# A change to a kernel

A Trainium2 kernel in raw Bass. Each change is traced through the code before it is run; then its result is given, and at the end why.

## The inputs

The reference program's inputs, by name, type and shape:

~~~text
x: float32 [8, 128, 512]
itok_B_0_7: int32 [8]
itok_B_0_2: int32 [8]
L0_cond_W: float32 [512, 512]
L0_cond_Wr: float32 [8, 512]
L0_cond_A: float32 [8, 16, 512]
L0_cond_B: float32 [8, 512, 16]
L0_attn_in_proj_w: float32 [18560, 512]
L0_attn_conv_w: float32 [10240, 1, 4]
L0_attn_conv_b: float32 [10240]
L0_attn_dt_bias: float32 [128]
L0_attn_A_log: float32 [128]
L0_attn_D: float32 [128]
L0_attn_norm_weight: float32 [8192]
L0_attn_out_proj_w: float32 [512, 8192]
L0_cond2_W: float32 [512, 512]
L0_cond2_lora_A: float32 [5, 512, 32]
L0_cond2_lora_B_w: float32 [512, 32]
L0_ffn_rmsnorm_weight: float32 [512]
L0_ffn_Wg: float32 [1376, 512]
L0_ffn_Wu: float32 [1376, 512]
L0_ffn_Wd: float32 [512, 1376]
~~~

## The kernel

This version passes the check below. Parts that the changes do not touch are left out, as marked.

~~~python
import concourse.bass as bass
from concourse import mybir
from contextlib import ExitStack
F32 = mybir.dt.float32
F32R = mybir.dt.float32r
BF16 = mybir.dt.bfloat16
I32 = mybir.dt.int32
ALU = mybir.AluOpType
ACT = mybir.ActivationFunctionType
AX = mybir.AxisListType
P = 128
NB, SEQ, DM = 8, 128, 512
TOK = NB * SEQ
HALF = TOK // 2
KT = DM // P
NH, HP = 128, 64
NG, NS = 8, 128
INTER = NH * HP
CT = INTER // P
GT = CT // NG
TAPS = 4
PAD = TAPS - 1
NCONV = 2 * NG + CT
NW = 1 + 2 * NG + 2 * CT
NE, RC = 8, 16
NL, RL = 5, 32
FF = 1376
FT = (FF + P - 1) // P
FP = FT * P
FR = FF - (FT - 1) * P
GU = 4 * (NG - 2)
DT = DM // P
CHUNKS = [(0, 512), (512, 512), (1024, FF - 1024)]
QMAX = 127.0
ROUND = 12582912.0
ROUTE_DIFF = 15
# ... lines 37 to 43 stand in the diff
def cut(start, size):
    return slice(start, start + size) if isinstance(start, int) else bass.ds(start, size)
def need(eng, sem, count):
    if isinstance(count, int) and count <= 0:
        return
    eng.wait_ge(sem, count)
def build(nc, x_tok, x_t, lang_ids, label_ids, cond_wt, cond_rt, cond_at, cond_bt, in_w, conv_w, conv_b,
          dt_bias, a_log, d_col, norm_col, out_wt, cond2_wt, lora_at, lora_bt, rms_w, w_gate_up, w_down, out):
    ctx = ExitStack()
    with ctx:
        place = [(nc.sbuf_base + 63) // 64 * 64]
        def room(nbytes):
            at = place[0]
            place[0] += (nbytes + 31) // 32 * 32
            assert place[0] <= nc.sbuf_usable_end, place[0]
            return at
        def sb(name, shape, dt, at=None):
            size = 2 if dt == BF16 else 4
            for n in shape[1:]:
                size *= n
            return nc.alloc_sbuf_tensor_at(name, shape, dt, offset=room(size) if at is None else at)
        def sem(name):
            return ctx.enter_context(nc.semaphore(name))
        ident = sb("ident", [P, P], F32)
        keep_ge = sb("keep_ge", [P, SEQ], F32)
        keep_gt = sb("keep_gt", [P, HALF], BF16)
# ... lines 70 to 74 left out
        dcol = sb("dcol", [P, CT], F32)
        ncol = sb("ncol", [P, CT], F32)
# ... lines 77 to 88 left out
        h_hi = sb("h_hi", [P, KT, TOK], F32R)
        h_lo = sb("h_lo", [P, KT, TOK], F32R)
        dts = sb("dts", [P, NB, NH], F32)
        rows = sb("rows", [3 * 2 * GT, TOK], BF16)
        rows_next = sb("rows_next", [3 * 2 * GT, TOK], BF16, at_gu)
        at_xg = room(4 * GT * TOK)
        xg = sb("xg", [P, GT, TOK], F32, at_xg)
        at_xh = place[0]
        xh = [sb(f"xh{i}", [P, GT // 2, P], F32R) for i in range(2)]
        xl = [sb(f"xl{i}", [P, GT // 2, P], F32R) for i in range(2)]
        at_wo = place[0]
        wo_hi = sb("wo_hi", [P, GT // 2, DM], F32R)
        wo_lo = sb("wo_lo", [P, GT // 2, DM], F32R)
        wo_raw = [sb(f"wo_raw{i}", [P, DM], F32) for i in range(2)]
        at_wraw = place[0]
        w_raw = [sb(f"w_raw{i}", [P, KT, P], F32) for i in range(2)]
        w_hi = [sb(f"w_hi{i}", [P, KT, P], F32R) for i in range(2)]
        w_lo = [sb(f"w_lo{i}", [P, KT, P], F32R) for i in range(2)]
        pre0 = sb("pre0", [P, NB, PAD + SEQ], F32)
        cv0 = sb("cv0", [P, TOK], F32)
        hs = [sb(f"hs{i}", [P, TOK], F32) for i in range(2)]
        at_gate = room(4 * TOK)
        gate = sb("gate", [P, TOK], F32, at_gate)
        X = sb("X", [P, NB, P], F32)
        at_lm = room(8 * TOK)
# ... lines 114 to 120 stand in the diff
        cv = [cv0, sb("cv1", [P, TOK], F32, at_gate)]
        xT = sb("xT", [P, KT, TOK], F32, at_xg)
        cwt = sb("cwt", [P, KT, DM], F32, at_xg + 4 * KT * TOK)
        cat_ = sb("cat", [P, KT, P], F32, at_xg + 4 * KT * (TOK + DM))
        cbt = sb("cbt", [P, DM], F32, at_xg + 4 * KT * (TOK + DM + P))
        crt = sb("crt", [P, KT, NE], F32, at_xg + 4 * KT * (TOK + DM + P) + 4 * DM)
        gexp = sb("gexp", [P, NB, NE, RC], F32, at_wo)
        gts = sb("gts", [P, TOK], F32, at_wo + 4 * TOK)
        Hg = sb("Hg", [P, TOK], F32, at_wo + 8 * TOK)
# ... lines 130 to 138 left out
        au, ex, lg, u = (sb(n, [P, TOK], F32, at_xg + 4 * TOK * i) for i, n in enumerate(["au", "ex", "lg", "u"]))
        one_e, back, inv, zero = (sb(n, [P, TOK], F32, at_xg + 4 * TOK * (4 + i))
                                  for i, n in enumerate(["one_e", "back", "inv", "zero"]))
        sp = sb("sp", [P, TOK], F32, at_lm)
        xa = sb("xa", [P, TOK], F32, at_lm + 4 * TOK)
        parts = sb("parts", [P, 3, TOK], BF16, at_wo)
        hpar = sb("hpar", [P, 4], F32, at_s + 4 * NB * 14)
        wd_raw = sb("wd_raw", [P, FP], F32, at_xg)
        wd_q = sb("wd_q", [P, FP], BF16, at_wo + 6 * TOK)
        wd_t = sb("wd_t", [P, FT, P], BF16, at_wo + 6 * TOK + 2 * FP)
# ... lines 149 to 161 left out
        rms_s = fb("rms_s", [P, DM], F32)
        c2wt = fb("c2wt", [P, KT, DM], F32)
        lat = fb("lat", [P, KT, NL * RL], F32)
        lbt = fb("lbt", [RL, DM], F32)
        assert at_f[0] <= main_from + 4 * (NG * TOK + 2 * KT * TOK)
        at_f[0] = at_wraw
# ... lines 168 to 170 left out
        low = fb("low", [P, RL], F32)
# ... lines 172 to 180 left out
        q2 = fb("q2", [P, FP], BF16)
        q2t = fb("q2t", [P, FT, P], BF16)
        of = fb("of", [P, DM], F32)
        assert at_f[0] <= nc.sbuf_usable_end
        gu_dram = nc.dram_tensor("gu_dram", [P, GU, KT, P], BF16).ap()
        wd_dram = nc.dram_tensor("wd_dram", [P, FT, DM], BF16).ap()
        ws_dram = nc.dram_tensor("ws_dram", [GU + DT, P], F32).ap()
        seg_rows = nc.dram_tensor("seg_rows", [3, NH, TOK], BF16).ap()
        psA = ctx.enter_context(nc.psum_tensor("psA", [P, TOK], F32))
        psB = ctx.enter_context(nc.psum_tensor("psB", [P, TOK], F32))
        psC = ctx.enter_context(nc.psum_tensor("psC", [P, TOK], F32))
# ... lines 192 to 198 stand in the diff
        wo_loaded = [sem("wo_loaded0"), sem("wo_loaded1")]
        rows_loaded, rows_kept, seg_stored = sem("rows_loaded"), sem("rows_kept"), sem("seg_stored")
        consts = sem("consts")
        dve_consts = sem("dve_consts")
        logits_done, route = sem("logits_done"), sem("route")
        route_exp, gexp_done = sem("route_exp"), sem("gexp_done")
        low_done, gt_done, gt_copied, hg_done = sem("low_done"), sem("gt_done"), sem("gt_copied"), sem("hg_done")
        h_done, h_hi_done, h_lo_done = sem("h_done"), sem("h_hi_done"), sem("h_lo_done")
        dt_done, dt_act, dt_dve, dtT_done, dts_done = (sem("dt_done"), sem("dt_act"), sem("dt_dve"), sem("dtT_done"),
# ... lines 208 to 213 left out
        xt_ready, x_done, gate_ready, gate_done = sem("xt_ready"), sem("x_done"), sem("gate_ready"), sem("gate_done")
        y_ready, y_done, xg_done, sq_steps = sem("y_ready"), sem("y_done"), sem("xg_done"), sem("sq_steps")
        ssq_ready, var_done, rms_done = sem("ssq_ready"), sem("var_done"), sem("rms_done")
        wo_scaled, wo_hi_done, wo_lo_done = sem("wo_scaled"), sem("wo_hi_done"), sem("wo_lo_done")
        xh_done, xl_done, o_ready, acc_done = sem("xh_done"), sem("xl_done"), sem("o_ready"), sem("acc_done")
        stored = sem("stored")
        wd_loaded, wd_steps, wdt_ready, wdt_done = (sem("wd_loaded"), sem("wd_steps"), sem("wdt_ready"),
                                                    sem("wdt_done"))
        turned_stored = sem("turned_stored")
# ... lines 223 to 229 stand in the diff
        norm_steps, q1t_ready, q1t_done = sem("norm_steps"), sem("q1t_ready"), sem("q1t_done")
        gu_ready, chunk_scaled, silu_done, prod_done = (sem("gu_ready"), sem("chunk_scaled"), sem("silu_done"),
                                                        sem("prod_done"))
        low_steps, h_steps, h_rounded, out_steps = sem("low_steps"), sem("h_steps"), sem("h_rounded"), sem("out_steps")
        q2t_ready, q2t_done, down_ready = sem("q2t_ready"), sem("q2t_done"), sem("down_ready")
        block = ctx.enter_context(nc.Block())
        @block.sync
        def _(sp_):
            def load_w(w, slot):
                need(sp_, w_lo_done, w - 1)
                sp_.dma_start(w_raw[slot][:], in_w[cut(w, 1)].rearrange("a p k c -> (a p) k c")).then_inc(w_loaded[slot], 16)
            def load_wo(v, slot):
                need(sp_, wo_lo_done, v - 1)
                sp_.dma_start(wo_raw[slot][:], out_wt[cut(v * P, P)]).then_inc(wo_loaded[slot], 16)
# ... lines 244 to 251 left out
            sp_.dma_start(idi[:], lang_ids.rearrange("(a n) -> a n", a=1).to_broadcast([P, NB])).then_inc(cond_loaded, 16)
# ... lines 253 to 255 left out
            sp_.dma_start(lab_i[:], label_ids.rearrange("(a n) -> a n", a=1).to_broadcast([P, NB])).then_inc(par_loaded, 16)
# ... lines 257 to 289 left out
            def group(g, first, last):
                for c in range(GT):
# ... lines 292 to 304 left out
                    if not first or c >= 3:
                        load_wo(n - 3, (c + 1) % 2)
# ... lines 307 to 310 left out
                        need(sp_, gut_done, i + 1)
                        sp_.dma_start(gu_dram[:, cut(i, 1), :, :].rearrange("p a k c -> p (a k) c"), gu_t[:]
                                      ).then_inc(turned_stored, 16)
                    if not last or 23 + 2 * n < NW:
                        load_w(23 + 2 * n, 1)
                if last:
                    sp_.wait_ge(gu_steps, WQ * GU)
                    sp_.dma_start(ws_dram.rearrange("t p -> p t"), ws[:], allow_slow_non_contiguous=True).then_inc(ws_stored, 16)
            group(0, True, False)
# ... lines 320 to 336 stand in the diff
            for k in range(KT):
                sp_.dma_start(guT[:, k, :].rearrange("p (t c) -> p t c", c=P), gu_dram[:, 0:2 * FT, k, :]
                              ).then_inc(ffn_loaded, 16)
            sp_.dma_start(wdT[:], wd_dram).then_inc(ffn_loaded, 16)
            with sp_.Fori(0, NB) as t:
                sp_.wait_ge(out_steps, 2 * t + 2)
                sp_.dma_start(out[cut(t, 1)].rearrange("b s d -> (b s) d"),
                              acc[:, cut(t, 1), :].rearrange("p a d -> p (a d)")).then_inc(stored, 16)
            sp_.wait_ge(stored, 16 * NB)
        @block.gpsimd
        def _(pool):
# ... lines 348 to 368 left out
            def out_low(v, i, high=wo_hi, low=wo_lo):
                need(pool, wo_hi_done, v + 1)
                nc.gpsimd.tensor_tensor(low[:, i, :], wo_raw[i % 2][:], high[:, i, :].bitcast(F32),
                                        ALU.subtract).then_inc(wo_lo_done, 1)
            def group(g, first, last):
                for c in range(GT + (1 if last else 0)):
# ... lines 375 to 377 left out
                    if not (first and c == 0):
                        tile, base = (c - 1) % GT, (2 * GT - 1) * (g if c else g - 1)
                        need(pool, xg_done, n)
# ... lines 381 to 388 left out
                    if c == GT:
                        pool.wait_ge(gate_ready, CT)
                        out_low(CT - 4, 0, wo_hi2, wo_lo2)
                        out_low(CT - 3, 1, wo_hi2, wo_lo2)
# ... lines 393 to 405 left out
            for i in range(2, 4):
                out_low(CT - 4 + i, i, wo_hi2, wo_lo2)
# ... lines 408 to 413 left out
        def _(act):
# ... lines 415 to 429 left out
            for half, ps in enumerate((psX, psO)):
                act.wait_ge(gt_done, half + 1)
                nc.scalar.activation(gts[:, half * HALF:(half + 1) * HALF], ps[:], ACT.Copy).then_inc(gt_copied, 1)
            for o, ps in enumerate((psB, psC, psA, psB)):
# ... lines 434 to 438 left out
            nc.scalar.activation(au[:], psA[:], ACT.Abs, bias=hpar[:, 0:1]).then_inc(dt_act, 1)
# ... lines 440 to 442 left out
            act.wait_ge(dve_consts, 2)
            nc.scalar.activation(lg[:], ex[:], ACT.Ln, bias=ones[:, 0:1]).then_inc(dt_act, 1)
            split_w(0, 1)
            def rounding(x, q, inv_, steps, first, rounded, at, part):
# ... lines 447 to 449 left out
                else:
                    need(act, rounded, at + 1)
# ... lines 452 to 478 left out
            def scan_ahead():
                keep_rows(0)
                conv_in(2 * NG, 0, psA, 2)
# ... lines 482 to 486 left out
            def out_scaled(v, slot):
                need(act, wo_loaded[slot], 8 * (v - slot) + 16)
                nc.scalar.activation(wo_raw[slot][:], wo_raw[slot][:], ACT.Copy, scale=ncol[:, cut(v, 1)]).then_inc(wo_scaled, 1)
            def out_high(v, slot, i, to=wo_hi):
                need(act, wo_scaled, v + 1)
                if to is wo_hi:
                    need(act, o_ready, 2 * (v - i))
                nc.scalar.activation(to[:, i, :], wo_raw[slot][:], ACT.Copy).then_inc(wo_hi_done, 1)
# ... lines 495 to 499 left out
            def xg_high(gp, half, t, close=False):
                need(act, xg_done, GT * gp + 4 + 4 * half)
                u_ = 2 * NB * gp + NB * half + t
                if t >= 2 or close:
                    need(act, o_ready, u_ - 1)
                nc.scalar.activation(xh[t % 2][:], xg[:, 4 * half:4 * half + 4, t * P:(t + 1) * P],
                                     ACT.Copy).then_inc(xh_done, 1)
            def group(g, first, last):
                for c in range(GT):
# ... lines 509 to 512 left out
                    if not tail:
                        conv_in(2 * NG + 1 + n, 0, psA, 1)
                        if not last or 20 + 2 * n < NW:
                            split_w(0, 10 + n)
                    if burst is not None:
                        xg_high(g - 1, burst, 0)
                        xg_high(g - 1, burst, 1)
# ... lines 520 to 525 left out
                    if burst is not None:
                        xg_high(g - 1, burst, 2)
                    if not tail:
                        q = 2 * NG + 1 + n
                        need(act, conv_taps, PAD * (q + 1))
                        need(act, xg_done, n)
                        nc.scalar.activation(hs[(c + 1) % 2][:], cv[0][:], ACT.Silu).then_inc(conv_done, 1)
                    if burst is not None:
                        xg_high(g - 1, burst, 3)
                    need(act, gate_ready, n + 1)
                    need(act, xg_done, n)
                    nc.scalar.activation(gate[:], psB[:], ACT.Silu).then_inc(gate_done, 1)
                    if not first or c >= 4:
                        out_scaled(n - 4, c % 2)
# ... lines 540 to 542 left out
                        gu_round(4 * (g - 1) + turn, 1)
                    if not last or 21 + 2 * n < NW:
                        split_w(1, 10 + n)
                    if burst is not None:
                        for t in range(4, NB):
                            xg_high(g - 1, burst, t)
                    if not first or c >= 4:
                        out_high(n - 4, c % 2, c % 4)
            group(0, True, False)
# ... lines 552 to 565 stand in the diff
                need(act, x1t_ready, t + 1)
                if not isinstance(t, int) or t:
                    need(act, x2_ready, t)
                nc.scalar.activation(x1t[:].rearrange("p k c -> p (k c)"), psX[:], ACT.Copy).then_inc(x1t_done, 1)
            def low_turned(t):
                need(act, lowt_ready, t + 1)
                nc.scalar.activation(lowt[:], psO[0:RL, 256:256 + P], ACT.Copy, scale=0.5).then_inc(lowt_done, 1)
            def mean_squared(t):
                need(act, x2_ready, t + 1)
                nc.scalar.activation(sqx[:], psC[:, 0:DM], ACT.Square, accum_out=fst[:, 0:1]).then_inc(ssqf_done, 1)
# ... lines 576 to 578 left out
            def ffn(t):
                adapt, norm = not isinstance(t, int) or t + 2 < NB, not isinstance(t, int) or t + 1 < NB
                if norm:
                    norm_round(t + 1)
                if adapt:
                    x_turned(t + 2)
                for i, (a, m) in enumerate(CHUNKS):
                    need(act, chunk_scaled, 6 * t + 2 * i + 1)
                    nc.scalar.activation(gs[:, a:a + m], gs[:, a:a + m], ACT.Silu).then_inc(silu_done, 1)
                if adapt and (not isinstance(t, int) or t + 3 < NB):
                    copy_x(t + 3)
                for part in range(2):
# ... lines 591 to 606 stand in the diff
                ffn(t)
            for t in range(NB - 3, NB):
                ffn(t)
        @block.vector
        def _(dve):
            V = nc.vector
            V.memset(ones[:], 1.0).then_inc(dve_consts, 1)
            for i in range(2):
                last = V.memset(pre[i][:, :, 0:PAD], 0.0)
            last.then_inc(dve_consts, 1)
            dve.wait_ge(consts, 7)
            V.tensor_tensor(pick[:], ident[0:48, 0:16], ident[0:48, 16:32], ALU.add).then_inc(dve_consts, 1)
            for b in range(HALF // SEQ):
                last = V.tensor_tensor(keep_gt[:, b * SEQ:(b + 1) * SEQ], keep_ge[:], ident[:], ALU.subtract)
            last.then_inc(dve_consts, 1)
            dve.wait_ge(dve_consts, 4)
            V.tensor_tensor(pick[:], pick[:], ident[0:48, 32:48], ALU.add).then_inc(dve_consts, 1)
            V.tensor_copy(ident_b[:], ident[:]).then_inc(dve_consts, 1)
# ... lines 625 to 630 left out
            wide = lambda a: a.unsqueeze(2).to_broadcast([P, NB, NE])
            over = lambda a: a.unsqueeze(1).to_broadcast([P, NB, NE])
# ... lines 633 to 636 left out
            step(V.scalar_tensor_tensor(S["logit"][:], S["eq"][:], 5.0,
                                        psX[:, 0:NB * NE].rearrange("p (b e) -> p b e", b=NB), ALU.mult, ALU.add))
# ... lines 639 to 648 left out
            assert count[0] == ROUTE_DIFF
# ... lines 650 to 658 left out
            V.tensor_copy(gexp[:].rearrange("p b e r -> p (b e) r"),
                          S["gate1"][:].rearrange("p b e -> p (b e)").unsqueeze(2).to_broadcast([P, NB * NE, RC])
                          ).then_inc(gexp_done, 1)
            dve.wait_ge(low_done, 1)
            for half in range(2):
                dve.wait_ge(gt_copied, half + 1)
                V.tensor_tensor(Hg[:, half * HALF:(half + 1) * HALF], psA[:, half * HALF:(half + 1) * HALF],
                                gts[:, half * HALF:(half + 1) * HALF], ALU.mult).then_inc(hg_done, 1)
            for o, ps in enumerate((psB, psC, psA, psB)):
# ... lines 668 to 714 left out
            V.tensor_scalar(u[:], psA[:], hpar[:, 0:1], 0.0, ALU.add, ALU.max).then_inc(dt_dve, 1)
# ... lines 716 to 728 left out
            def mask_g(g):
                need(dve, g_ready, g + 1)
                V.tensor_tensor(G[:, cut(g, 1), :, :].rearrange("p a b l -> p (a b) l"),
                                psC[:].rearrange("p (b l) -> p b l", b=NB),
                                keep_ge[:].unsqueeze(1).to_broadcast([P, NB, SEQ]), ALU.mult).then_inc(g_done, 1)
# ... lines 734 to 737 left out
            def dt_turned():
                for half, ps in enumerate((psX, psO)):
# ... lines 740 to 754 left out
            def wd_turned(m):
                for i, (ps, a, b) in enumerate(((psX, 0, 8), (psO, 8, FT))):
# ... lines 757 to 773 left out
            last.then_inc(dve_consts, 1)
# ... lines 775 to 780 left out
            def finish(m, tile):
                need(dve, y_ready, m + 1)
                V.scalar_tensor_tensor(hs[tile % 2][:], hs[tile % 2][:], dcol[:, cut(m, 1)], psC[:], ALU.mult,
                                       ALU.add).then_inc(y_done, 1)
                need(dve, y_done, m + 1)
                need(dve, gate_done, m + 1)
                V.tensor_tensor(xg[:, tile, :], hs[tile % 2][:], gate[:], ALU.mult).then_inc(xg_done, 1)
            def scan(n, k):
                need(dve, seg_ready, 4 * n + k + 1)
                need(dve, y_ready, n)
                V.tensor_tensor_scan(LM[:, k // 2, (k % 2) * HALF:(k % 2 + 1) * HALF], psX[:], keep_gt[:], 0.0,
                                     ALU.add, ALU.mult).then_inc(scan_done, 1)
            def xg_low(gp, half, t):
                u_ = 2 * NB * gp + NB * half + t
                need(dve, xh_done, u_ + 1)
                V.tensor_tensor(xl[t % 2][:], xg[:, 4 * half:4 * half + 4, t * P:(t + 1) * P],
                                xh[t % 2][:].bitcast(F32), ALU.subtract).then_inc(xl_done, 1)
            def add_out(gp, half, t, ps):
                u_ = 2 * NB * gp + NB * half + t
                need(dve, rms_done, gp + 1)
                need(dve, o_ready, u_ + 1)
                V.scalar_tensor_tensor(acc[:, t, :], ps, r_col[:, 2 * NB + t:2 * NB + t + 1], acc[:, t, :],
                                       ALU.mult, ALU.add).then_inc(acc_done, 1)
            def decay_times_g(n, c, k):
                need(dve, decay_done, 2 * n + k // 2 + 1)
                part = LM[:, k // 2, (k % 2) * HALF:(k % 2 + 1) * HALF]
# ... lines 807 to 810 left out
            def variance(gp):
                need(dve, ssq_ready, gp + 1)
                V.tensor_scalar(r_col[:, 0:NB], psO[:, 0:NB], 1.0 / (GT * P), 1e-5, ALU.mult, ALU.add).then_inc(var_done, 1)
            def drain_burst(gp, half):
                for t in range(NB):
                    add_out(gp, half, t, (psX, psO)[t % 2][:])
                    if t + 2 < NB:
                        xg_low(gp, half, t + 2)
            def group(g, first, last):
                for c in range(GT):
# ... lines 821 to 824 left out
                    if not (first and c == 0):
                        finish(n - 1, (c - 1) % GT)
# ... lines 827 to 832 left out
                    V.tensor_tensor(X[:].rearrange("p b (j c) -> p b j c", j=2),
                                    psC[:].rearrange("p (b j c) -> p b j c", b=NB, j=2),
                                    dts[:, :, cut(2 * n, 2)].unsqueeze(3).to_broadcast([P, NB, 2, HP]),
# ... lines 836 to 851 left out
                    if burst is not None:
                        xg_low(g - 1, burst, 0)
                        xg_low(g - 1, burst, 1)
# ... lines 855 to 865 left out
                    if not tail:
                        tap(q, 0, 1)
                        tap(q, 0, 0)
                    if burst == 0:
                        variance(g - 1)
                    if burst is not None:
                        drain_burst(g - 1, burst)
            group(0, True, False)
# ... lines 874 to 894 stand in the diff
                                label_sel[:, cut(t, 1), :].rearrange("p a l -> p (a l)").unsqueeze(2).to_broadcast([P, NL, RL]),
                                ALU.mult).then_inc(low_steps, 1)
                dve.wait_ge(low_steps, 2 * t + 1)
                V.tensor_reduce(low[:], lowm[:].rearrange("p a r -> p r a"), AX.X, ALU.add).then_inc(low_steps, 1)
            def mean_square(t):
                need(dve, ssqf_done, t + 1)
                V.tensor_scalar(fst[:, 1:2], fst[:, 0:1], 1.0 / DM, 1e-6, ALU.mult, ALU.add).then_inc(norm_steps, 1)
            def normed(t):
                need(dve, rmsf_done, t + 1)
                V.scalar_tensor_tensor(x3[:], psC[:, 0:DM], fst[:, 2:3], rms_s[:], ALU.mult, ALU.mult).then_inc(norm_steps, 1)
                scales(x3[:], (fst[:, 3:4], fst[:, 4:5]), fst[:, 5:6], xscale[:, cut(t, 1)], norm_steps,
                       NORM_STEPS * t + 2, after=True)
            def norm_turned(t):
                need(dve, q1t_ready, t + 1)
                clipped(q1t[:].rearrange("p k c -> p (k c)"), psX).then_inc(q1t_done, 1)
            def h_turned(t):
                for i, (ps, a, b) in enumerate(((psX, 0, 8), (psO, 8, FT))):
                    need(dve, q2t_ready, 2 * t + i + 1)
                    clipped(q2t[:, a:b, :].rearrange("p b c -> p (b c)"), ps).then_inc(q2t_done, 1)
            def finish_tile(t):
                need(dve, down_ready, t + 1)
                V.scalar_tensor_tensor(of[:], psC[:, DM:2 * DM], hscale[:, cut(t, 1)], wd_s[:], ALU.mult, ALU.mult
# ... lines 917 to 920 left out
            def ffn(t):
# ... lines 922 to 928 left out
                for i, (a, m) in enumerate(CHUNKS):
                    need(dve, gu_ready, 6 * t + 2 * i + 1)
                    lo = (i % 2) * HALF
                    V.scalar_tensor_tensor(gs[:, a:a + m], psA[:, lo:lo + m], xscale[:, cut(t, 1)], gu_s[:, a:a + m],
                                           ALU.mult, ALU.mult).then_inc(chunk_scaled, 1)
                    need(dve, gu_ready, 6 * t + 2 * i + 2)
                    V.scalar_tensor_tensor(us[:, a:a + m], psB[:, lo:lo + m], xscale[:, cut(t, 1)],
# ... lines 936 to 939 left out
                    need(dve, silu_done, 3 * t + i + 1)
                    need(dve, chunk_scaled, 6 * t + 2 * i + 2)
                    V.tensor_tensor(us[:, a:a + m], us[:, a:a + m], gs[:, a:a + m], ALU.mult).then_inc(prod_done, 1)
                need(dve, prod_done, 3 * t + 3)
                scales(us[:], (fst[:, 6:7], fst[:, 7:8]), fst[:, 8:9], hscale[:, cut(t, 1)], h_steps, H_STEPS * t)
                if norm:
                    norm_turned(t + 1)
                if adapt:
# ... lines 948 to 958 stand in the diff
            ffn(NB - 2)
            ffn(NB - 1)
            h_turned(NB - 1)
            finish_tile(NB - 1)
        @block.tensor
        def _(pe):
            M = nc.tensor.matmul
            def half_of(ps, half):
                return ps[:, half * HALF:(half + 1) * HALF]
            pe.wait_ge(crt_loaded, 16)
            for k in range(KT):
                pe.wait_ge(x_loaded[k], 16)
                for t in range(NB):
                    last = M(psX[:, t * NE:(t + 1) * NE], xT[:, k, t * P:(t + 1) * P], crt[:, k, :],
# ... lines 973 to 975 left out
            for half in range(2):
                for k in range(KT):
                    last = M(half_of(psA, half), cat_[:, k, :], half_of(xT[:, k, :], half), start=k == 0, stop=k == KT - 1)
            last.then_inc(low_done, 1)
            def base(o, ps):
                for half in range(2):
                    for k in range(KT):
                        M(half_of(ps, half), cwt[:, k, o * P:(o + 1) * P], half_of(xT[:, k, :], half), start=k == 0, stop=False)
            def lora(o, ps):
                for half in range(2):
                    pe.wait_ge(hg_done, half + 1)
                    last = M(half_of(ps, half), cbt[:, o * P:(o + 1) * P], half_of(Hg, half), start=False, stop=True)
                last.then_inc(h_done, 1)
            base(0, psB)
            base(1, psC)
            pe.wait_ge(consts, 7)
            pe.wait_ge(gexp_done, 1)
            for t in range(NB):
                ps = (psX, psO)[t // 4]
                last = M(ps[:, (t % 4) * P:(t % 4 + 1) * P], gexp[:, t].rearrange("p e r -> p (e r)"), ident[:],
# ... lines 996 to 998 left out
            lora(0, psB)
            lora(1, psC)
            base(2, psA)
            lora(2, psA)
            pe.wait_ge(h_lo_done, 1)
            base(3, psB)
            lora(3, psB)
            pe.wait_ge(h_lo_done, KT)
            def project(w, slot, ps, ready, between=None):
                need(pe, w_lo_done, w + 1)
                for half in range(2):
                    for k in range(KT):
                        M(half_of(ps, half), w_hi[slot][:, k, :], half_of(h_hi[:, k, :], half), start=k == 0, stop=False)
                        M(half_of(ps, half), w_hi[slot][:, k, :], half_of(h_lo[:, k, :], half), start=False, stop=False)
                        last = M(half_of(ps, half), w_lo[slot][:, k, :], half_of(h_hi[:, k, :], half), start=False,
# ... lines 1014 to 1017 left out
            project(0, 0, psA, dt_done)
            pe.wait_ge(dt_act, 2)
            pe.wait_ge(dt_dve, 1)
            def gram(g):
                need(pe, conv_done, 2 * g + 2)
                need(pe, g_done, g)
                for b in range(NB):
                    last = M(psC[:, b * SEQ:(b + 1) * SEQ], hs[0][:, b * SEQ:(b + 1) * SEQ], hs[1][:, b * SEQ:(b + 1) * SEQ],
# ... lines 1026 to 1036 left out
            def turn_wd(m):
                need(pe, wd_rounded, 2 * m + 2)
                need(pe, wdt_done, 2 * m)
                for i, (ps, a, b) in enumerate(((psX, 0, 8), (psO, 8, FT))):
# ... lines 1041 to 1047 left out
            pe.wait_ge(dve_consts, 6)
# ... lines 1049 to 1052 left out
            def turn_dt():
                pe.wait_ge(dt_dve, DT_SP)
                pe.wait_ge(wdt_done, 2 * DT)
                for b in range(NB):
                    ps = (psX, psO)[b // 4]
# ... lines 1058 to 1062 left out
            project(17, 1, psA, conv_ready)
            pe.wait_ge(dts_done, 2)
            pe.wait_ge(dve_consts, 5)
            def spread(g, c, k):
# ... lines 1067 to 1069 left out
                M(psX[:], pick[:, 2 * c + k // 2:2 * c + k // 2 + 1].to_broadcast([6 * GT, P]),
                  half_of(rows, k % 2), start=True, stop=True).then_inc(seg_ready, 1)
            def out_tiles(gp, half):
                need(pe, wo_lo_done, GT * gp + 4 * half + 4)
                for t in range(NB):
                    u_ = 2 * NB * gp + NB * half + t
                    need(pe, xl_done, u_ + 1)
                    if half == 0 and t == 1:
                        need(pe, var_done, gp + 1)
                    if t >= 2:
                        need(pe, acc_done, u_ - 1)
                    ps = (psX, psO)[t % 2]
                    for i in range(4):
                        M(ps[:], xh[t % 2][:, i, :], wo_hi[:, i, :], start=i == 0, stop=False)
# ... lines 1084 to 1110 stand in the diff
                    last = M(psO[:, t:t + 1], sqsum[:, t * P:(t + 1) * P], ones[:, 0:1], start=True, stop=True)
                last.then_inc(ssq_ready, 1)
            def group(g, first, last_):
                for c in range(GT):
                    n = GT * g + c
                    tail = last_ and c == GT - 1
                    burst = None if first else BURSTS.get(c)
                    if not first and c - 1 in BURSTS:
                        need(pe, acc_done, 2 * NB * (g - 1) + NB * (BURSTS[c - 1] + 1))
                    spread(g, c, 0)
                    if not tail:
                        need(pe, conv_evac, 2 * (2 * NG + 1 + n))
                        project(18 + 2 * n, 0, psA, conv_ready, lambda: spread(g, c, 1))
# ... lines 1124 to 1132 left out
                    for b in range(NB):
                        last = nc.tensor.transpose(psC[:, b * P:(b + 1) * P], hs[c % 2][:, b * P:(b + 1) * P], ident[:])
# ... lines 1135 to 1145 left out
                    need(pe, gate_done, n)
                    w = 18 + 2 * n if tail else 19 + 2 * n
                    project(w, 0 if tail else 1, psB, gate_ready)
                    if burst == 0:
                        sum_squares(g - 1)
# ... lines 1151 to 1153 left out
                    need(pe, x_done, n + 1)
                    for k in range(4):
                        need(pe, lm_done, 4 * n + k + 1)
                        j, half = k // 2, k % 2
                        for b in range(4 * half, 4 * half + 4):
                            last = M(psC[HP * j:HP * (j + 1), b * SEQ:(b + 1) * SEQ], X[:, b, HP * j:HP * (j + 1)],
                                     LM[:, j, b * SEQ:(b + 1) * SEQ], start=True, stop=True)
                    last.then_inc(y_ready, 1)
            group(0, True, False)
# ... lines 1163 to 1172 stand in the diff
                    need(pe, q1t_done, t - 1)
                for k in range(KT):
                    last = nc.tensor.transpose(psX[:, k * P:(k + 1) * P], x1s[:, k * P:(k + 1) * P], ident[:])
                last.then_inc(x1t_ready, 1)
            def adapt_base(t):
                need(pe, x1t_done, t + 1)
                if not isinstance(t, int) or t:
                    need(pe, norm_steps, NORM_STEPS * (t - 1) + 2)
                for k in range(KT):
                    M(psC[:, 0:DM], x1t[:, k, :], c2wt[:, k, :], start=k == 0, stop=False)
                if not isinstance(t, int) or t >= 3:
                    need(pe, q2t_done, 2 * (t - 2))
                for k in range(KT):
                    last = M(psO[:, 0:NL * RL], x1t[:, k, :], lat[:, k, :], start=k == 0, stop=k == KT - 1)
                last.then_inc(lowf_ready, 1)
            def adapt_low(t):
                need(pe, low_steps, 2 * t + 2)
                nc.tensor.transpose(psO[0:RL, 256:256 + P], low[:], ident[:]).then_inc(lowt_ready, 1)
                need(pe, lowt_done, t + 1)
                M(psC[:, 0:DM], lowt[:], lbt[:], start=False, stop=True).then_inc(x2_ready, 1)
            def turn_norm(t):
                need(pe, norm_rounded, 2 * t + 2)
                for k in range(KT):
                    last = nc.tensor.transpose(psX[:].bitcast(BF16)[:, k * P:(k + 1) * P], q1[:, k * P:(k + 1) * P], ident_b[:])
                last.then_inc(q1t_ready, 1)
            def gate_up(t):
                need(pe, q1t_done, t + 1)
                for i, (a, m) in enumerate(CHUNKS):
                    lo = (i % 2) * HALF
                    for j, (ps, col) in enumerate(((psA, a), (psB, FF + a))):
                        if i == 2 or i == 0 and (not isinstance(t, int) or t):
                            need(pe, chunk_scaled, 6 * t + (j - 1 if i == 0 else 1 + j))
                        for k in range(KT):
                            last = M(ps[:, lo:lo + m], q1t[:, k, :], guT[:, k, col:col + m], start=k == 0, stop=k == KT - 1)
                        last.then_inc(gu_ready, 1)
            def turn_h(t):
                need(pe, h_rounded, 2 * t + 2)
                for i, (ps, a, b) in enumerate(((psX, 0, 8), (psO, 8, FT))):
                    for k in range(a, b):
                        last = nc.tensor.transpose(ps[:].bitcast(BF16)[:, (k - a) * P:(k - a + 1) * P],
                                                   q2[:, k * P:(k + 1) * P], ident_b[:])
                    last.then_inc(q2t_ready, 1)
            def down_product(t):
                need(pe, q2t_done, 2 * t + 2)
                for k in range(FT):
                    rows_ = P if k < FT - 1 else FR
                    last = M(psC[:, DM:2 * DM], q2t[0:rows_, k, :], wdT[0:rows_, k, :], start=k == 0, stop=k == FT - 1)
                last.then_inc(down_ready, 1)
            def ffn(t):
# ... lines 1222 to 1228 left out
                if down_:
                    turn_h(t - 1)
                if adapt:
                    adapt_base(t + 2)
                if norm:
                    if down_:
                        need(pe, q2t_done, 2 * t - 1)
                    turn_norm(t + 1)
                if down_:
# ... lines 1238 to 1250 stand in the diff
            ffn(NB - 2)
            ffn(NB - 1)
            turn_h(NB - 1)
            down_product(NB - 1)
def kernel(**inputs):
    import numpy as np
    import concourse.bacc as bacc
    from concourse.bass_utils import run_bass_kernel_spmd
    a = {k: np.asarray(v) for k, v in inputs.items()}
    w_in = a["L0_attn_in_proj_w"].reshape(NW, P, KT, P).transpose(0, 3, 2, 1)
    gates, scans, bs, cs, dt = 0, CT, 2 * CT, 2 * CT + NG, NW - 1
    order = [dt] + [t + g for g in range(NG) for t in (bs, cs)] + [scans]
    for n in range(CT):
        order += ([scans + n + 1] if n + 1 < CT else []) + [gates + n]
    conv_order = [t - scans for t in order[1:2 * NG + 1]] + list(range(CT))
    conv_w = a["L0_attn_conv_w"].reshape(NCONV, P, TAPS)[conv_order].transpose(1, 0, 2)
    conv_b = a["L0_attn_conv_b"].reshape(NCONV, P)[conv_order].T
    arrays = {
        "x_tok": a["x"],
        "x_t": a["x"].reshape(TOK, DM).T,
# ... lines 1271 to 1281 left out
        "d_col": np.repeat(a["L0_attn_D"].reshape(CT, 2), HP, axis=1).T,
        "norm_col": a["L0_attn_norm_weight"].reshape(CT, P).T,
        "out_wt": a["L0_attn_out_proj_w"].T,
        "cond2_wt": a["L0_cond2_W"].T,
        "lora_at": a["L0_cond2_lora_A"].transpose(1, 0, 2).reshape(DM, NL * RL),
        "lora_bt": a["L0_cond2_lora_B_w"].T,
        "rms_w": a["L0_ffn_rmsnorm_weight"],
# ... lines 1289 to 1299 left out
~~~

## The check

Each version is built for the chip and then run in the instruction-level simulator with its race detector on. The run must end, and the outputs must be finite and agree with the reference within bounds. A version can fail by a data race, a semaphore race, a deadlock, NaN or inf, wrong values, a read of memory that it has not written, or a refusal by the build. The simulator fills memory that was never written with NaN and refuses most reads of bytes that still belong to an earlier tile. The race detector takes semaphore waits and drains, with what follows from them, as order. Queue order serves between TensorE's matmuls and transposes, except in the row-tile case below; on another engine it does not order a compute instruction's write after an earlier compute instruction's read, whatever the distance. It also counts as data races, when nothing orders them, two engines on one PSUM bank and 32-partition quadrant, reads included; two matmuls from different row tiles of one tiling mode into one bank and quadrant; and two Pool instructions in which different Q7 cores both read or both write the same 16 partitions, the cores being counted from each operand's start partition. A wait on an engine's compute instruction covers its earlier compute instructions. Most reads of SBUF or PSUM bytes last written under another tensor's name are refused, padding included.

## Change 1, to the kernel above

~~~diff
--- before.py
+++ after.py
@@ -37,7 +37,7 @@
 DT_SP, DT_PARTS = 9, 15
 COND_LOADS = 16 * 4
 NORM_STEPS, H_STEPS = 6, 4
-FFN_LOADS = 16 * 11
+ADAPTER_LOADS, FFN_LOADS = 16 * 4, 16 * 7
 WQ = 4
 BURSTS = {0: 0, 4: 1}
 DVE_TURN = (1, 2, 5, 6)
@@ -114,7 +114,8 @@
         LM = sb("LM", [P, 2, TOK], F32, at_lm)
         at_sq = room(8 * TOK)
         wo_hi2 = sb("wo_hi2", [P, GT // 2, DM], F32R, at_lm)
-        wo_lo2 = sb("wo_lo2", [P, GT // 2, DM], F32R, at_wraw)
+        wo_lo2 = sb("wo_lo2", [P, GT // 2, DM], F32R, at_gate)
+        assert at_lm == at_gate + 8 * TOK
         sq = sb("sq", [P, TOK], F32, at_sq)
         sqsum = sb("sqsum", [P, TOK], F32, at_sq + 4 * TOK)
         pre = [pre0, sb("pre1", [P, NB, PAD + SEQ], F32, at_sq)]
@@ -192,7 +193,11 @@
         psX = ctx.enter_context(nc.psum_tensor("psX", [P, HALF], F32))
         psO = ctx.enter_context(nc.psum_tensor("psO", [P, HALF], F32))
         conv_ps = [psA, psB]
-        tail_ps = [psX[:]] + [ps[:, half * HALF:(half + 1) * HALF] for ps in (psA, psB, psC) for half in range(2)]
+        cut_half = lambda k: slice(k * HALF, (k + 1) * HALF)
+        def tail_bank(half, t):
+            if half == 0:
+                return ([psX[:]] + [ps[:, cut_half(k)] for ps in (psA, psB, psC) for k in range(2)] + [psX[:]])[t], t // 7
+            return (psA, psB)[t % 4 // 2][:, cut_half(t % 2)], t + 2 if t < 4 else NB + t - 3
         crt_loaded, x_loaded = sem("crt_loaded"), [sem(f"x_loaded{k}") for k in range(KT)]
         cond_loaded, par_loaded, acc_loaded = sem("cond_loaded"), sem("par_loaded"), sem("acc_loaded")
         w_loaded = [sem("w_loaded0"), sem("w_loaded1")]
@@ -223,7 +228,7 @@
         gu_loaded, gu_steps, gut_ready, gut_done = (sem("gu_loaded"), sem("gu_steps"), sem("gut_ready"),
                                                     sem("gut_done"))
         wd_rounded, gu_rounded, norm_rounded = sem("wd_rounded"), sem("gu_rounded"), sem("norm_rounded")
-        ws_stored, ffn_loaded = sem("ws_stored"), sem("ffn_loaded")
+        ws_stored, adapter_loaded, ffn_loaded = sem("ws_stored"), sem("adapter_loaded"), sem("ffn_loaded")
         x1s_done, x1t_ready, x1t_done = sem("x1s_done"), sem("x1t_ready"), sem("x1t_done")
         lowf_ready, lowt_ready, lowt_done = sem("lowf_ready"), sem("lowt_ready"), sem("lowt_done")
         x2_ready, ssqf_done, rmsf_done = sem("x2_ready"), sem("ssqf_done"), sem("rmsf_done")
@@ -320,17 +325,18 @@
             with sp_.Fori(1, NG - 1) as g:
                 group(g, False, False)
             group(NG - 1, False, True)
-            for v in range(CT - 3, CT):
-                load_wo(v, v % 2)
+            load_wo(CT - 3, (CT - 3) % 2)
             sp_.wait_ge(lm_done, 4 * CT)
             sp_.wait_ge(gate_ready, CT)
+            spread_of = lambda a: a.rearrange("(a n) -> a n", a=1)
+            sp_.dma_start(c2wt[:], cond2_wt.rearrange("(k p) e -> p k e", p=P)).then_inc(adapter_loaded, 16)
+            sp_.dma_start(lat[:], lora_at.rearrange("(k p) e -> p k e", p=P)).then_inc(adapter_loaded, 16)
+            sp_.dma_start(lbt[:], lora_bt).then_inc(adapter_loaded, 16)
+            sp_.dma_start(rms_s[:], spread_of(rms_w).to_broadcast([P, DM])).then_inc(adapter_loaded, 16)
+            for v in range(CT - 2, CT):
+                load_wo(v, v % 2)
             sp_.wait_ge(turned_stored, 16 * (DT + GU))
             sp_.wait_ge(ws_stored, 16)
-            sp_.dma_start(c2wt[:], cond2_wt.rearrange("(k p) e -> p k e", p=P)).then_inc(ffn_loaded, 16)
-            sp_.dma_start(lat[:], lora_at.rearrange("(k p) e -> p k e", p=P)).then_inc(ffn_loaded, 16)
-            sp_.dma_start(lbt[:], lora_bt).then_inc(ffn_loaded, 16)
-            spread_of = lambda a: a.rearrange("(a n) -> a n", a=1)
-            sp_.dma_start(rms_s[:], spread_of(rms_w).to_broadcast([P, DM])).then_inc(ffn_loaded, 16)
             flat = ws_dram.rearrange("t p -> (t p)")
             sp_.dma_start(gu_s[:], spread_of(flat[0:2 * FP]).to_broadcast([P, 2 * FP])).then_inc(ffn_loaded, 16)
             sp_.dma_start(wd_s[:], spread_of(flat[GU * P:GU * P + DM]).to_broadcast([P, DM])).then_inc(ffn_loaded, 16)
@@ -552,14 +558,6 @@
             with act.Fori(1, NG - 1) as g:
                 group(g, False, False)
             group(NG - 1, False, True)
-            act.wait_ge(y_ready, CT)
-            for half in range(2):
-                for t in range(NB):
-                    xg_high(NG - 1, half, t, close=True)
-                    if half == 0 and 1 <= t < 5:
-                        out_scaled(CT - 5 + t, (t - 1) % 2)
-                    if half == 0 and 2 <= t < 6:
-                        out_high(CT - 6 + t, t % 2, t - 2, wo_hi2)
             def copy_x(t):
                 nc.scalar.activation(x1s[:], acc[:, cut(t, 1), :].rearrange("p a d -> p (a d)"), ACT.Copy).then_inc(x1s_done, 1)
             def x_turned(t):
@@ -591,16 +589,33 @@
                     rounding(us[:], q2[:, 0:FF], fst[:, 7:8], h_steps, H_STEPS * (t + 1), h_rounded, 2 * t, part)
                     if adapt:
                         (low_turned, mean_squared)[part](t + 2)
-            act.wait_ge(acc_done, 2 * NB * NG)
+            at = 2 * NB * (NG - 1)
+            act.wait_ge(y_ready, CT)
+            for t in range(NB):
+                xg_high(NG - 1, 0, t, close=True)
+                if 1 <= t < 5:
+                    out_scaled(CT - 5 + t, (t - 1) % 2)
+                if 2 <= t < 6:
+                    out_high(CT - 6 + t, t % 2, t - 2, wo_hi2)
+            for t in range(3):
+                xg_high(NG - 1, 1, t, close=True)
+            act.wait_ge(acc_done, at + NB + 1)
             copy_x(0)
+            xg_high(NG - 1, 1, 3, close=True)
             x_turned(0)
+            xg_high(NG - 1, 1, 4, close=True)
+            xg_high(NG - 1, 1, 5, close=True)
             low_turned(0)
             mean_squared(0)
+            act.wait_ge(acc_done, at + NB + 2)
             copy_x(1)
+            xg_high(NG - 1, 1, 6, close=True)
+            xg_high(NG - 1, 1, 7, close=True)
             x_turned(1)
             norm_round(0)
             low_turned(1)
             mean_squared(1)
+            act.wait_ge(acc_done, at + 2 * NB)
             copy_x(2)
             ffn(0)
             with act.Fori(1, NB - 3) as t:
@@ -874,21 +889,6 @@
             with dve.Fori(1, NG - 1) as g:
                 group(g, False, False)
             group(NG - 1, False, True)
-            xg_low(NG - 1, 0, 0)
-            xg_low(NG - 1, 0, 1)
-            finish(CT - 1, GT - 1)
-            for t in range(2, NB):
-                xg_low(NG - 1, 0, t)
-                if t == 6:
-                    variance(NG - 1)
-            for u_ in range(2 * NB):
-                add_out(NG - 1, u_ // NB, u_ % NB, tail_ps[u_ % len(tail_ps)])
-                if u_ < NB:
-                    xg_low(NG - 1, 1, u_)
-            dve.wait_ge(acc_done, 2 * NG * NB)
-            V.memset(q2[:], 0.0).then_inc(dve_consts, 1)
-            dve.wait_ge(dve_consts, 8)
-            dve.wait_ge(ffn_loaded, FFN_LOADS)
             def low_part(t):
                 need(dve, lowf_ready, t + 1)
                 V.tensor_tensor(lowm[:], psO[:, 0:NL * RL].rearrange("p (a r) -> p a r", a=NL),
@@ -948,11 +948,44 @@
                     low_part(t + 2)
                 if down_:
                     finish_tile(t - 1)
+            def tail_add(half, t):
+                add_out(NG - 1, half, t, tail_bank(half, t)[0])
+            xg_low(NG - 1, 0, 0)
+            xg_low(NG - 1, 0, 1)
+            finish(CT - 1, GT - 1)
+            for t in range(2, NB):
+                xg_low(NG - 1, 0, t)
+                if t == 6:
+                    variance(NG - 1)
+            tail_add(0, 0)
+            xg_low(NG - 1, 1, 0)
+            tail_add(0, 1)
+            xg_low(NG - 1, 1, 1)
+            for t in range(1, 4):
+                tail_add(0, 2 * t)
+                tail_add(0, 2 * t + 1)
+                xg_low(NG - 1, 1, t + 1)
+            tail_add(1, 0)
+            tail_add(1, 1)
+            xg_low(NG - 1, 1, 5)
+            dve.wait_ge(adapter_loaded, ADAPTER_LOADS)
             low_part(0)
+            tail_add(1, 2)
+            xg_low(NG - 1, 1, 6)
+            tail_add(1, 3)
+            xg_low(NG - 1, 1, 7)
             mean_square(0)
             normed(0)
+            tail_add(1, 4)
+            tail_add(1, 5)
             low_part(1)
+            tail_add(1, 6)
+            tail_add(1, 7)
             norm_turned(0)
+            dve.wait_ge(acc_done, 2 * NG * NB)
+            V.memset(q2[:], 0.0).then_inc(dve_consts, 1)
+            dve.wait_ge(dve_consts, 8)
+            dve.wait_ge(ffn_loaded, FFN_LOADS)
             ffn(0)
             with dve.Fori(1, NB - 2) as t:
                 ffn(t)
@@ -1084,27 +1117,27 @@
                         M(ps[:], xh[t % 2][:, i, :], wo_lo[:, i, :], start=False, stop=False)
                         last = M(ps[:], xl[t % 2][:, i, :], wo_hi[:, i, :], start=False, stop=i == 3)
                     last.then_inc(o_ready, 1)
-            def last_tiles(half):
-                need(pe, wo_lo_done, GT * (NG - 1) + 4 * half + 4)
-                for t in range(NB):
-                    u_ = 2 * NB * (NG - 1) + NB * half + t
-                    if half == 0 and t == 0:
-                        need(pe, acc_done, u_)
-                    if half == 0 and t == 3:
-                        need(pe, gate_done, CT)
-                    if half == 0 and t == 5:
-                        need(pe, xg_done, CT)
-                        sum_squares(NG - 1)
-                    need(pe, xl_done, u_ + 1)
-                    if NB * half + t >= len(tail_ps):
-                        need(pe, acc_done, u_ + 1 - len(tail_ps))
-                    ps = tail_ps[(NB * half + t) % len(tail_ps)]
-                    high, low = ((wo_hi, wo_lo), (wo_hi2, wo_lo2))[half]
-                    for i in range(4):
-                        M(ps, xh[t % 2][:, i, :], high[:, i, :], start=i == 0, stop=False)
-                        M(ps, xh[t % 2][:, i, :], low[:, i, :], start=False, stop=False)
-                        last = M(ps, xl[t % 2][:, i, :], high[:, i, :], start=False, stop=i == 3)
-                    last.then_inc(o_ready, 1)
+            def last_tile(half, t):
+                at = 2 * NB * (NG - 1)
+                if t == 0:
+                    need(pe, wo_lo_done, GT * (NG - 1) + 4 * half + 4)
+                if half == 0 and t == 0:
+                    need(pe, acc_done, at)
+                if half == 0 and t == 3:
+                    need(pe, gate_done, CT)
+                if half == 0 and t == 5:
+                    need(pe, xg_done, CT)
+                    sum_squares(NG - 1)
+                need(pe, xl_done, at + NB * half + t + 1)
+                ps, added = tail_bank(half, t)
+                if added:
+                    need(pe, acc_done, at + added)
+                high, low = ((wo_hi, wo_lo), (wo_hi2, wo_lo2))[half]
+                for i in range(4):
+                    M(ps, xh[t % 2][:, i, :], high[:, i, :], start=i == 0, stop=False)
+                    M(ps, xh[t % 2][:, i, :], low[:, i, :], start=False, stop=False)
+                    last = M(ps, xl[t % 2][:, i, :], high[:, i, :], start=False, stop=i == 3)
+                last.then_inc(o_ready, 1)
             def sum_squares(gp):
                 need(pe, sq_steps, (2 * GT - 1) * (gp + 1))
                 for t in range(NB):
@@ -1163,10 +1196,6 @@
             with pe.Fori(1, NG - 1) as g:
                 group(g, False, False)
             group(NG - 1, False, True)
-            for half in range(2):
-                last_tiles(half)
-            pe.wait_ge(acc_done, 2 * NB * NG)
-            pe.wait_ge(ffn_loaded, FFN_LOADS)
             def turn_x(t):
                 need(pe, x1s_done, t + 1)
                 if not isinstance(t, int) or t >= 2:
@@ -1238,13 +1267,26 @@
                     down_product(t - 1)
                 if adapt:
                     adapt_low(t + 2)
+            for t in range(NB):
+                last_tile(0, t)
+            for t in range(3):
+                last_tile(1, t)
+            pe.wait_ge(acc_done, 2 * NB * (NG - 1) + NB)
             turn_x(0)
+            last_tile(1, 3)
+            pe.wait_ge(adapter_loaded, ADAPTER_LOADS)
             adapt_base(0)
+            last_tile(1, 4)
             adapt_low(0)
+            last_tile(1, 5)
             turn_x(1)
+            last_tile(1, 6)
             adapt_base(1)
+            last_tile(1, 7)
             turn_norm(0)
             adapt_low(1)
+            pe.wait_ge(acc_done, 2 * NB * NG)
+            pe.wait_ge(ffn_loaded, FFN_LOADS)
             ffn(0)
             with pe.Fori(1, NB - 2) as t:
                 ffn(t)
~~~

### Trace

1. The diff in order.
   - Constants: FFN_LOADS falls to 16*7 and ADAPTER_LOADS becomes 16*4.
   - `wo_lo2` moves from `at_wraw` to `at_gate`, with an assert on `at_lm`.
   - `tail_ps` becomes `tail_bank(half, t)`, returning a PSUM half and a count of adds to wait for.
   - New semaphore `adapter_loaded`.
   - sync: the c2wt, lat, lbt and rms_s loads move ahead of `load_wo` for CT-2 and CT-1 and of the `turned_stored` and `ws_stored` waits.
   - ACT: the tail `xg_high` calls interleave with copy_x, x_turned, low_turned and mean_squared, with partial `acc_done` waits.
   - DVE: the tail adds and `xg_low` calls interleave with low_part, mean_square and normed; the `q2` memset and FFN wait move later.
   - PE: `last_tiles` becomes `last_tile`, interleaved with turn_x, adapt_base, adapt_low and turn_norm.

2. Numbers. CT = 64, GT = 8, NG = 8, NB = 8, so `at = 2 * NB * (NG - 1)` = 112. Seven earlier groups give 16 each, so at the tail's start `acc_done`, `xh_done`, `xl_done` and `o_ready` settle at 112. The loads add up: 4 adapter loads, then gu_s, wd_s, four guT slices and wdT make 7.

3. Does `wo_lo2` at `at_gate` fit? It takes 4*512*4 = 8192 bytes; gate and X are 4096 each, so it ends at `at_lm`, as the assert demands. Who still reads gate and X? gate is read last by `finish(CT-1, GT-1)`, and X by the `y_ready` matmuls. Pool reaches `out_low(CT - 4, 0, wo_hi2, wo_lo2)` in its c == GT trip after `need(pool, xg_done, n)`. The line defining n there is left out; with n = GT*g+c it is 64, and `xg_done` 64 follows `finish(63)`, which follows `y_ready` 64. Both readers are then done.

4. Are the banks of `tail_bank` guarded? Half 0: t=0 psX, t=1..6 psA0, psA1, psB0, psB1, psC0, psC1, and t=7 psX with added = 1, the add of tile (0,0). Half 1: t=0 psA0 after 2 adds, t=3 psB1 after 5, t=4 psA0 after 9 (tile (1,0) added), t=7 psB1 after 12. Each count is the add that drains that bank. `turn_x(0)` takes psX after `acc_done` 120, when tile (0,7) has been added. `adapt_base(0)` takes psC half 0 and psO; (0,5) is among those 120, and variance's read of psO precedes the adds on DVE.

5. Are the adapter loads early enough to clobber something? sync waits `lm_done` 256 and `gate_ready` 64 before them. The assert bounds that area to 4*(NG*TOK+2*KT*TOK) bytes, the size of G, h_hi and h_lo, whose last readers those waits cover. The definition of `main_from` is left out; the printed lines show no conflict. `load_wo(62)` needs `wo_lo_done` 61, reached when Pool does out_low(60) after ACT's out_high(60) at t=2, so no cycle arises.

6. Half 0 by hand.
   - ACT issues `xg_high(7,0,t)` for t=0..7, each waiting `o_ready` 111+t.
   - DVE does xg_low (0,0..7) with finish and variance between.
   - PE runs tiles (0,0)..(0,6), then (0,7) after `acc_done` 113, which DVE's `tail_add(0, 0)` supplies.
   - ACT's `xg_high(1,0)` waits `o_ready` 119 and `(1,1)` waits 120. Both are met: tiles up to (0,6) and (0,7).

   `xh_done` is 112+8 = 120 after half 0.

7. Half 1 on ACT. `for t in range(3): xg_high(NG - 1, 1, t, close=True)` brings `xh_done` to 123; the third call waits `o_ready` 121, tile (1,0). Next comes `act.wait_ge(acc_done, at + NB + 1)`, that is 121, then `copy_x(0)`, and only after that `xg_high(NG - 1, 1, 3, close=True)`, which makes `xh_done` 124.

8. Half 1 on DVE. Values of `acc_done` after each line:
   - `tail_add(0, 0)`: 113, then `xg_low(1,0)` needs `xh_done` 121: met.
   - `tail_add(0, 1)`: 114, then `xg_low(1,1)` needs 122: met.
   - loop t=1: adds (0,2) and (0,3) give 116, then `xg_low(NG - 1, 1, 2)` needs 123: met by ACT's third call, since tile (1,0) needs only `xl_done` 121, `acc_done` 114 and `wo_lo_done` 64.
   - loop t=2: adds (0,4) and (0,5) give 118, then `xg_low(NG - 1, 1, 3)`. Here u_ = 112+8+3 = 123, so `need(dve, xh_done, u_ + 1)` waits for 124.

9. Can that wait be met? `xh_done` 124 comes only from ACT's `xg_high(1,3)`, which sits behind ACT's wait for `acc_done` 121. DVE is the sole incrementer of `acc_done`, through `add_out`, and stands at 118. The remaining adds (0,6), (0,7) and (1,0) follow the stuck `xg_low` on the same queue; `tail_add(1, 0)` comes after the loop's t=3 trip, which has yet another xg_low (1,4). The Trainium skill's PSUM page says the ScalarE and VectorE queues are strict FIFO, so neither engine passes its wait. ACT waits on DVE and DVE on ACT.

10. Could PE or Pool break it? PE runs (1,0), (1,1) and (1,2), then waits `acc_done` 120, above 118. Pool increments neither semaphore, nor does sync, whose later lines come to await `out_steps`. The ring stays closed whatever the timings.

11. Remaining places, briefly. `copy_x(0)` at 121 reads acc[:, 0] after its last add; `copy_x(1)` at 122 likewise. x1s is reused only after `x1t_ready`. `turn_norm(0)` writes psX after adapt_base(1) has waited `x1t_done` 2. No fault shows there, and these lie past the stuck point.

12. Weighing. The banks close on printed lines, and the moved `wo_lo2` does with n = GT*g+c. The ring of step 9 holds on every schedule and involves no omitted line: ACT holds `xg_high(1,3)` until 121 adds, and DVE holds adds 119 to 121 until that copy. The forecast is that the run stops there with ACT, DVE and PE waiting for ever.

Verdict before the run: it deadlocks (chance of passing: 2 in 100).

### Result

The version deadlocked.

~~~text
DeadlockException: Deadlock detected!
simulate(): machine quiescent with 8 timeline(s) still parked — deadlock:
  Core 0: ACT waits for DVE, DVE waits for ACT.
  The program has branches, so an instruction said to be still to come may never run.
  Core 0: ACT is stuck at I-2453 (Activation, kernel.py:562): acc_done (Sem162) is 118 and must be >= 121. DVE I-4657 (TensorScalarPtr, kernel.py:817) would add 1, but comes 2 instructions after I-4654, where DVE is stuck; 9 more instructions would add to it.
  Core 0: DVE is stuck at I-4654 (TensorTensor, kernel.py:811): xh_done (Sem159) is 123 and must be >= 124. ACT I-2456 (Activation, kernel.py:511) would add 1, but comes 2 instructions after I-2453, where ACT is stuck; 4 more instructions would add to it.
  Core 0: PE is stuck at I-8642 (EventSemaphore, just before kernel.py:1204): acc_done (Sem162) is 118 and must be >= 120. DVE I-4657 (TensorScalarPtr, kernel.py:817) would add 1, but comes 2 instructions after I-4654, where DVE is stuck; 9 more instructions would add to it.
  Core 0: PL is stuck at I-1156 (TensorTensor, kernel.py:416): norm_steps (Sem188) is 0 and must be >= 1. DVE I-4687 (TensorScalarPtr, kernel.py:901) would add 1, but comes 20 instructions after I-4654, where DVE is stuck; 23 more instructions would add to it.
  Core 0: SP is stuck at I-9133 (FusedRegOps, just before kernel.py:349): out_steps (Sem198) is 0 and must be >= 2. DVE I-4899 (TensorScalarPtr, kernel.py:916) would add 1, but comes 120 
~~~

## Trying a fix

Step 9 found it: ACT holds at `acc_done` 118 of 121, DVE at `xh_done` 123 of 124. The slip recurs at `xg_low(NG - 1, 1, 4)`, needing 125 before `tail_add(1, 0)`. Both `xg_high` calls must precede ACT's wait; this leaves the DVE interleaving intact.

~~~diff
--- before.py
+++ after.py
@@ -598,11 +598,9 @@
                 if 2 <= t < 6:
                     out_high(CT - 6 + t, t % 2, t - 2, wo_hi2)
-            for t in range(3):
+            for t in range(5):
                 xg_high(NG - 1, 1, t, close=True)
             act.wait_ge(acc_done, at + NB + 1)
             copy_x(0)
-            xg_high(NG - 1, 1, 3, close=True)
             x_turned(0)
-            xg_high(NG - 1, 1, 4, close=True)
             xg_high(NG - 1, 1, 5, close=True)
             low_turned(0)
~~~

The moved copies wait for `o_ready` 122 and 123, from tiles (1,1) and (1,2), which PE issues before its wait for 120. DVE can then reach 120, take `xg_low(NG - 1, 1, 4)` and add 121. Later copies need 124 to 126, supplied by tiles (1,3) to (1,5) ahead of the dependent transposes. Slot reuse stays guarded. The remaining risk is a hidden race in the early adapter work, whose buffers are partly defined on left-out lines. Chance of passing: 84 in 100.

The patched version passed the check.

The pass confirms that the ring is gone and that the later adapter work is clean in the simulator; the patched version was not run on a chip. The patch cures the fault by order alone and adds no wait. It gives up issuing `copy_x(0)` ahead of two `xg_high` calls. "Both `xg_high` calls must precede ACT's wait" holds for a repair on ACT only: on DVE, `xg_low(NG - 1, 1, 3)` and `xg_low(NG - 1, 1, 4)` could instead follow `tail_add(1, 0)`.

## Why change 1 failed

A count may be awaited only where the increments that reach it do not themselves stand behind work of the waiting engine that is still to come. The rule comes from the code's counts; the Trainium skill's PSUM page adds that the ScalarE and VectorE queues are strict FIFO. Before the change, ACT issued every tail `xg_high` ahead of its one wait for all the adds. A chip would hang too, since no increment can arrive on any schedule.

The trace in hindsight. The forecast was right. Steps 7 to 9 decided it, and the message prints the counts they reached; PE's wait in step 10 matches as well. Step 9 names the three adds still missing up to 121, and the message's one plus nine more makes ten up to 128. It also points at the second `xg_low`, (1,4), which the repair had to serve as well. Step 3 rested on a left-out line for n, and step 5 on the left-out `main_from`. The patched version's pass bears out both for the simulator.

To carry over. When a tail is interleaved across two in-order engines, list each engine's waits and increments in issue order with real counts, and check that there is no pair of waits, one on each engine, of which each stands before the increment that the other needs. One such wait alone closes no ring between the two engines: in the patched version DVE still waits for `xh_done` 124 before add 121, but ACT issues that copy before its wait for 121.
